# A change to a kernel

A Trainium2 kernel in raw Bass. Each change is traced through the code before it is run; then its result is given, and at the end why.

## The inputs

From the reference program:

~~~python
kernel_name = 'mk_xattn_ffn_d2_seqx_r4_08d087'
~~~

The reference program's inputs, by name, type and shape:

~~~text
x: float32 [8, 112, 256]
ctx_512: float32 [8, 375, 128]
L0_xattn_Wq: float32 [256, 256]
L0_xattn_bq: float32 [256]
L0_xattn_Wk: float32 [128, 256]
L0_xattn_bk: float32 [256]
L0_xattn_Wv: float32 [128, 256]
L0_xattn_bv: float32 [256]
L0_ffn_gate_W: float32 [8, 256]
L0_ffn_W_gate: float32 [8, 1024, 256]
L0_ffn_W_up: float32 [8, 1024, 256]
L0_ffn_W_down: float32 [8, 256, 1024]
L1_xattn_Wq: float32 [256, 256]
L1_xattn_bq: float32 [256]
L1_xattn_Wk: float32 [128, 256]
L1_xattn_bk: float32 [256]
L1_xattn_Wv: float32 [128, 256]
L1_xattn_bv: float32 [256]
L1_xattn_Wo: float32 [256, 256]
L1_xattn_bo: float32 [256]
L1_ffn_w1: float32 [8, 1024, 256]
L1_ffn_w2: float32 [8, 256, 512]
L1_ffn_router_w: float32 [8, 256]
~~~

## The kernel

This version passes the check below. Parts that the changes do not touch are left out, as marked.

~~~python
from contextlib import ExitStack
import concourse.bass as bass
from concourse import mybir
ALU = mybir.AluOpType
ACT = mybir.ActivationFunctionType
F32 = mybir.dt.float32
F16 = mybir.dt.float16
I32 = mybir.dt.int32
U32 = mybir.dt.uint32
AX = mybir.AxisListType
ds = bass.ds
B, T, D = 8, 112, 256
KEYS, C = 375, 128
KC, NKC = 125, 3
KD = D // 128
E = 8
TOPK = 2
HEADS, DK = 16, 16
HP = 4
NTOK = B * T
SLOTS = 128
TILES = (NTOK * TOPK + E * (SLOTS - 1)) // SLOTS
CPE = NTOK // SLOTS
FC = 256
PHASES = (1024 // FC, 512 // FC)
EW = KD * 2 * FC + (FC // 128) * D
WSCALE = 256.0
EPS = 1e-5
NB = 4
SINK_ITERS, SINK_EPS = 20, 0.05
SINK_SEGS = 3
SINK_TURNS = (SINK_ITERS - 2) // SINK_SEGS
assert SINK_SEGS * SINK_TURNS + 2 == SINK_ITERS
class Chain:
    def __init__(self, eng, sem):
        self.eng, self.sem, self.base, self.n = eng, sem, 0, 0
    def __call__(self, ins):
        self.n += 1
        ins.then_inc(self.sem, 1)
        self.eng.wait_ge(self.sem, self.base + self.n)
    def enter(self, i, per, start):
        self.base, self.n = start + i * per, 0
    def leave(self, per, trips, start):
        assert self.n == per, (self.n, per)
        self.base, self.n = start + trips * per, 0
    @property
    def now(self):
        return self.base + self.n
class Step:
    def __init__(self, i, k):
        self.i, self.k = i, k
    def __add__(self, n):
        return self.i * 4 + (self.k + n)
    @property
    def at(self):
        return self + 0
class Batch:
    def __init__(self, i, k):
        self.i, self.k = i, k
    def __add__(self, n):
        return Batch(self.i, self.k + n)
def count(b, per, n):
    if isinstance(b, Batch):
        assert b.k * per + n >= 0
        return b.i * (2 * per) + (b.k * per + n)
    return b * per + n
def parity(b):
    return (b.k if isinstance(b, Batch) else b) % 2
TAIL = {0: "rcT", 3: "wo", 12: "xnT2", 14: "logits"}
NEXT = {1: "v0", 5: "xnT1", 6: "v1", 7: "q", 8: "k0", 9: "k1", 10: "k2", 11: "k3"}
BOTH = {**TAIL, **NEXT}
def unit_count(b, kind, name):
    order = [kind[h] for h in sorted(kind)]
    if isinstance(b, Batch) or b in range(1, B):
        first = count(b, len(BOTH), 2 * len(NEXT) - len(BOTH))
    else:
        first = {-1: 0, 0: len(NEXT), B: B * len(BOTH) - len(TAIL)}[b]
    return first + order.index(name)
def norm_count(b, second):
    if second:
        return count(b, 2, 2 * B + 4) if isinstance(b, Batch) or b < B - 2 else 2 * B + b + B + 1
    return count(b, 2, 2 * B - 1) if isinstance(b, Batch) or b > 1 else 2 * B + b + 1
def unit_bank(kind, name):
    return 6 + [kind[h] for h in sorted(kind)].index(name) % 2
def slot3(h):
    return 1 if h == HEADS - 1 else h % 3
def before3(h):
    return {0: -4, 1: -1, 2: -2, HEADS - 1: HEADS - 3}.get(h, h - 3)
def build(nc, a):
    ctx = ExitStack()
    with ctx:
        def sb(name, shape, dt=F32):
            return ctx.enter_context(nc.sbuf_tensor(name, shape, dt))
        sems = {}
        def S(name):
            if name not in sems:
                sems[name] = ctx.enter_context(nc.semaphore(name))
            return sems[name]
        pb = [ctx.enter_context(nc.psum_tensor(f"bank{i}", [128, 512], F32)) for i in range(8)]
        pall = None
        xg_dram = nc.dram_tensor("expert_rows", [TILES * SLOTS, D], F32, kind="Internal").ap()
        ys_dram = nc.dram_tensor("expert_results", [TILES * SLOTS, D], F32, kind="Internal").ap()
# ... lines 103 to 113 left out
        bq0 = sb("bq0", [128, KD])
        bk0 = sb("bk0", [128, KD])
        bv0 = sb("bv0", [T, D])
        fold = sb("fold", [128, 2 * C + 4])
        wq1 = sb("wq1", [128, KD, HP * 128])
        wk1 = sb("wk1", [C, HP * 128])
        wv1 = sb("wv1", [C, D])
        wo1 = sb("wo1", [128, HP, D])
        bq1 = sb("bq1", [128, HP])
        bq1s = sb("bq1s", [128, HP])
        bk1 = sb("bk1", [128, HP])
        lowrow = sb("lowrow", [128, 1])
        bv1 = sb("bv1", [128, HP])
        bo1 = sb("bo1", [T, D])
        router = sb("router", [128, 2, KD, E])
# ... lines 129 to 174 left out
        REGION = 10752
        region = sb("region", [128, REGION])
        XT = TILES * KD * 128
# ... lines 178 to 182 left out
        def carve(p, *dims):
            n = 1
            for v in dims:
                n *= v
            v = region[0:p, at[0]:at[0] + n]
            at[0] += n
            assert at[0] <= REGION, at
            if len(dims) == 1:
                return v
            names = "abcd"[:len(dims)]
            return v.rearrange(f"p ({' '.join(names)}) -> p {' '.join(names)}",
                               **{k: d for k, d in zip(names[1:], dims[1:])})
        def carve16(p, *dims):
            n = 1
            for v in dims:
                n *= v
            v = carve(p, (n + 1) // 2).bitcast(F16)[:, 0:n]
            names = "abcd"[:len(dims)]
            return v.rearrange(f"p ({' '.join(names)}) -> p {' '.join(names)}",
                               **{k: d for k, d in zip(names[1:], dims[1:])})
        NP = 4
        probs = carve(T, NP, KEYS)
        both = at[0]
# ... lines 206 to 210 left out
        upd0 = carve(T, NB, D)
        wq0T = carve(128, KD, D)
        wk0T = carve(128, KD, C)
        wv0 = carve(C, D)
        at[0] = both
        kst = carve16(128, 2 * HP, KEYS)
# ... lines 217 to 220 left out
        qlo = carve16(128, 2 * HP, T)
        v1h = carve16(KC, 2 * NKC, HEADS, 2, DK)
        eThi = carve16(KC, 3, NKC * T)
        eTlo = carve16(KC, 3, NKC * T)
        rce = carve(T, HEADS * 2 * DK)
        rcT = carve(128, HP * T)
        catT = carve(128, HP * T)
        nb1 = carve(T, HEADS)
        rs1 = carve(T, 2, HEADS)
        rc1 = carve(T, HEADS)
        def bc(ap, shape):
            return ap.to_broadcast(shape) if hasattr(ap, "to_broadcast") else ap.broadcast(shape)
        block = ctx.enter_context(nc.Block())
        NPH = sum(PHASES)
        def w_src(c0):
            return a["wst"][:, c0]
        def rows_in(eng, lay):
            eng.wait_ge(S("scattered"), 16 * TOPK * B * (lay + 1))
            n = TILES // 3
            for part in range(3):
                eng.dma_start(yacc[:, part * n:(part + 1) * n, :],
                              xg_dram.rearrange("(s p) d -> p s d", p=SLOTS)[:, part * n:(part + 1) * n, :]
                              ).then_inc(S(f"rows_in{part}"), 16)
        def results(eng, lay):
            eng.wait_ge(S("y_acc"), TILES * sum(PHASES[:lay + 1]))
            eng.dma_start(ys_dram.rearrange("(s p) d -> p s d", p=SLOTS), yacc).then_inc(S("ys_out"), 16)
        @block.sync
        def _(sp):
            sp.dma_start(x[:], a["x"].rearrange("b t d -> t b d")).then_inc(S("x_in"), 16)
            for dst, src in ((wq0T, "wq0T"), (wk0T, "wk0T"), (wv0, "wv0"), (bq0, "bq0"), (bk0, "bk0"),
                             (bv0, "bv0"), (wq1, "wq1"), (wk1, "wk1"), (wv1, "wv1"), (wo1, "wo1"),
                             (bq1, "bq1"), (bk1, "bk1"), (bv1, "bv1"), (bo1, "bo1"), (router, "router"), (lowrow, "lowrow")):
                sp.dma_start(dst[:], a[src]).then_inc(S("weights_in"), 16)
            def ctx_in(i, u, wait):
                if wait is not None:
                    sp.wait_ge(S("k_sb"), wait * HP)
                sp.dma_start(ctT[:, u, :], a["ctxT"][:, ds(i * 2 + u, 1), :].rearrange("p o k -> p (o k)")
                             ).then_inc(S(f"ctx_in{u}"), 16)
            def ctx0_in(b):
                if b >= NB:
                    sp.wait_ge(S("z_ps"), b - NB + 1)
                sp.dma_start(ct0[:, b % NB, :], a["ctxT"][:, b, :]).then_inc(S(f"ctx0_in{b % NB}"), 16)
                sp.dma_start(ctN[:, b % NB, :, :], a["ctxN"][:, b, :, :]).then_inc(S(f"ctx0_in{b % NB}"), 16)
            def chunk_in(c, v, wait):
                if wait is not None:
                    sp.wait_ge(S("w_hi"), wait * 2)
                    sp.wait_ge(S("w_lo"), wait * 2)
                sp.dma_start(stage[:, v, :], a["wst"][:, ds(c, 1), :].rearrange("p o n -> p (o n)")
                             ).then_inc(S(f"w_in{v}"), 16)
            for b in range(NB):
                ctx0_in(b)
            for c in range(E // 2):
                chunk_in(c, c % 2, c - 1 if c >= 2 else None)
            for b in range(NB, B):
                ctx0_in(b)
            for c in range(E // 2, E):
                chunk_in(c, c % 2, c - 1)
            for u in range(2):
                ctx_in(0, u, None)
            rows_in(sp, 0)
            with sp.Fori(E // 2, (PHASES[0] + 1) * E // 2) as i:
                for v in range(2):
                    chunk_in(i * 2 + v, v, i * 2 + v - 1)
            results(sp, 0)
            with sp.Fori(1, 4) as i:
                for u in range(2):
                    ctx_in(i, u, i * 2 - 1 + u)
            rows_in(sp, 1)
            with sp.Fori((PHASES[0] + 1) * E // 2, NPH * E // 2) as i:
                for v in range(2):
                    chunk_in(i * 2 + v, v, i * 2 + v - 1)
            results(sp, 1)
            for b in range(0, B, 2):
                sp.wait_ge(S("x_done"), b + 2)
                sp.dma_start(a["out"][b:b + 2].rearrange("b t d -> t b d"), x[:, b:b + 2, :]
                             ).then_inc(S("out_done"), 16)
            sp.wait_ge(S("out_done"), 16 * B // 2)
        @block.gpsimd
        def _(pool):
# ... lines 300 to 322 left out
            def root(n, u):
                pool.wait_ge(S("var_ready"), n)
                pool.tensor_tensor(rstd[:, u, :], vare[:, u, :], mhalf[:], ALU.pow
                                   ).then_inc(S("rstd_ready"), 1)
            def widen(n):
                pool.wait_ge(S("rc_ready"), n)
                pool.tensor_tensor(rce[:].rearrange("p (h d) -> p h d", h=HEADS),
                                   rc1[:].unsqueeze(2).to_broadcast([T, HEADS, 2 * DK]),
                                   ones[0:T, 0:2 * DK].unsqueeze(1).to_broadcast([T, HEADS, 2 * DK]),
                                   ALU.mult).then_inc(S("rc_wide"), 1)
            def gather(b):
                for k in range(TOPK):
                    pool.indirect_dma_start(
                        out=yg[:, k, b, :], out_offset=None, in_=ys_dram,
                        in_offset=bass.IndirectOffsetOnAxis(ap=slot[:, k, b:b + 1], axis=0),
                    ).then_inc(S(f"gathered{b}"), 16)
            def q_halves(b):
                u = parity(b)
                pool.wait_ge(S("q_in"), count(b, 1, 1))
                pool.tensor_tensor(qhi[:, u * HP:(u + 1) * HP, :], qf[:], ones[:, 0:1].unsqueeze(2).to_broadcast(
                    [128, HP, T]), ALU.mult).then_inc(S("q_hi"), 1)
                pool.wait_ge(S("q_hi"), count(b, 1, 1))
                pool.tensor_tensor(qlo[:, u * HP:(u + 1) * HP, :], qf[:], qhi[:, u * HP:(u + 1) * HP, :],
                                   ALU.subtract).then_inc(S("q_sb"), 1)
            def k_halves(b, m):
                pool.wait_ge(S("k_in"), count(b, HP, m + 1))
                if isinstance(b, Batch) or b or m:
                    pool.wait_ge(S("k_sb"), count(b, HP, m))
                pool.tensor_tensor(kmh[:], kf[:, m, :], lowrow[:].to_broadcast([128, KEYS]), ALU.mult
                                   ).then_inc(S("k_hi"), 1)
                pool.wait_ge(S("k_hi"), count(b, HP, m + 1))
                pool.tensor_tensor(kst[:, parity(b) * HP + m, :], kf[:, m, :], kmh[:], ALU.subtract
                                   ).then_inc(S("k_sb"), 1)
            for lay in range(2):
# ... lines 357 to 388 left out
                for k in range(TOPK):
                    for b in range(B):
                        pool.indirect_dma_start(
                            out=xg_dram, out_offset=bass.IndirectOffsetOnAxis(ap=slot[:, k, b:b + 1], axis=0),
                            in_=xn[:, b, :], in_offset=None).then_inc(S("scattered"), 16)
                pool.wait_ge(S("ys_out"), 16 * (lay + 1))
                if lay == 1:
                    for b in range(B):
                        gather(b)
        def pipeline(A, Bf, Cf, extra=None, eng=None):
            def step(s, par):
                A(s, par, None)
                Bf(Step(s.i, s.k - 1) if isinstance(s, Step) else s - 1, 1 - par)
                Cf(Step(s.i, s.k - 2) if isinstance(s, Step) else s - 2, par)
            A(0, 0, 0)
            A(1, 1, 1)
            Bf(0, 0)
            for s in (2, 3):
                step(s, s % 2)
            with eng.Fori(0, 4) as i:
                for q in range(4):
                    step(Step(i, 4 + q), q % 2)
                    if extra is not None:
                        extra(i, q // 2, q % 2)
            step(TILES - 1, 0)
            last = TILES - 1
            Bf(last, last % 2)
            Cf(last - 1, (last - 1) % 2)
            Cf(last, last % 2)
        @block.tensor
        def _(pe):
            pe.wait_ge(S("weights_in"), 16 * 16)
            pe.wait_ge(S("const"), 7)
            pe.wait_ge(S("pool_step"), 4)
            f = pb[7]
            for k in range(KD):
                for e in range(KD):
                    pe.matmul(f[:, k * C:(k + 1) * C], wq0T[:, e, k * 128:(k + 1) * 128], wk0T[:, e, :],
                              start=(e == 0), stop=(e == KD - 1))
            for e in range(KD):
                pe.matmul(f[:, 2 * C:2 * C + 1], wk0T[:, e, :], bq0[:, e:e + 1], start=(e == 0), stop=(e == 1))
            for k in range(KD):
                for e in range(KD):
                    pe.matmul(f[:, 2 * C + 1 + k:2 * C + 2 + k], wq0T[:, e, k * 128:(k + 1) * 128],
                              bk0[:, e:e + 1], start=(e == 0), stop=(e == 1))
            for e in range(KD):
                last = pe.matmul(f[:, 2 * C + 3:2 * C + 4], bq0[:, e:e + 1].to_broadcast([128, 128]),
                                 bk0[:, e:e + 1], start=(e == 0), stop=(e == 1))
            for m in range(HP):
                last = pe.matmul(pb[6][0:T, 0:D], bv1[:, m:m + 1].to_broadcast([128, T]), wo1[:, m, :],
                                 start=(m == 0), stop=(m == HP - 1))
            last.then_inc(S("fold_ps"), 1)
            pe.wait_ge(S("fold_sb"), 1)
            def turn(lay, i, half):
                for u in range(NB):
                    n = i * (2 * NB) + (half * NB + u + 1)
                    pe.wait_ge(S("ln_ready"), n)
                    for k in range(KD):
                        last = pe.transpose(pb[u][:, k * T:(k + 1) * T], xnb[:, u, k * 128:(k + 1) * 128],
                                            ident[0:T, 0:T])
                    last.then_inc(S("xnT_ps"), 1)
            def route(lay, i):
                for u in range(NB):
                    pe.wait_ge(S("xnT_sb"), i * (2 * NB) + (NB + u + 1))
                    for k in range(KD):
                        last = pe.matmul(pb[u][0:T, 256:256 + E], xnT[:, u, k, :], router[:, lay, k, :],
                                         start=(k == 0), stop=(k == 1))
                    last.then_inc(S("logit_ps"), 1)
            with pe.Fori(0, B // NB) as i:
# ... lines 458 to 489 left out
                for u in range(NB):
                    n = i * NB + (u + 1)
                    pe.wait_ge(S("z_sb"), n)
                    pe.matmul(pb[u][0:T, 0:D], zT[:, u, :], wv0[:], start=True, stop=True
                              ).then_inc(S("o_ps"), 1)
                turn(0, i, 1)
                route(0, i)
            def routing(lay):
                if lay == 0:
                    pe.wait_ge(S("cmax_part"), 1)
                    pe.transpose(pb[0][0:E, 0:T], cc[:], ident[0:T, 0:T]).then_inc(S("cmaxT"), 1)
                    pe.wait_ge(S("cdiag_ready"), 1)
                    pe.matmul(pb[1][0:T, 0:E], ones[0:E, 0:T], cdiag[:], start=True, stop=True
                              ).then_inc(S("cmax_all"), 1)
                    def colsum(n):
                        pe.wait_ge(S("colpart"), n)
                        pe.matmul(pb[0][0:T, 0:E], ones[0:T, 0:T], cl[:], start=True, stop=True
                                  ).then_inc(S("colsum"), 1)
                    colsum(1)
                    colsum(2)
                    with pe.Fori(0, SINK_SEGS) as j:
                        for k in range(SINK_TURNS):
                            colsum(j * SINK_TURNS + (3 + k))
                pe.wait_ge(S("mask_ready"), lay + 1)
                rank = pb[2][0:T, 0:B * E]
                pe.matmul(rank, lower16[:], m1h[:].rearrange("p b e -> p (b e)"), start=True, stop=False)
                for b in range(B - 1):
                    later = B - 1 - b
                    pe.matmul(pb[2][0:T, (b + 1) * E:B * E].rearrange("p (b e) -> p b e", e=E), ones16[:],
                              msk[:, b:b + 1, :].to_broadcast([T, later, E]), start=False, stop=False)
                pe.matmul(rank, lower16[:], m2h[:].rearrange("p b e -> p (b e)"), start=False, stop=True)
                for b in range(B):
                    last = pe.matmul(pb[3][0:T, 0:E], ones16[:], msk[:, b, :], start=(b == 0),
                                     stop=(b == B - 1))
                last.then_inc(S("rank_ps"), 1)
            def experts(lay):
                for s in range(TILES):
                    g0 = lay * TILES + s
                    pe.wait_ge(S(f"rows_in{s // (TILES // 3)}"), 16 * (lay + 1))
                    if s >= 8:
                        pe.wait_ge(S("xT_sb"), g0 - 7)
                    for k in range(KD):
                        last = pe.transpose(pb[s % 8][:, k * 128:(k + 1) * 128],
                                            yacc[:, s, k * 128:(k + 1) * 128], ident[:])
                    last.then_inc(S("rows_turned"), 1)
                pe.wait_ge(S("xT_sb"), TILES * (lay + 1))
                pe.wait_ge(S("te_ready"), lay + 1)
                regs = [pe.alloc_register(f"expert_at{lay}{q}") for q in range(4)]
                def expert_at(s):
                    return regs[(s.k if isinstance(s, Step) else s) % 4]
                for p in range(PHASES[lay]):
                    ph = sum(PHASES[:lay]) + p
                    G = ph * TILES
                    w = ph % 2
                    pe.wait_ge(S("w_lo"), (ph + 1) * E * 2)
                    pe.wait_ge(S("w_hi"), (ph + 1) * E * 2)
                    def gate_up(s, par, first):
                        pe.reg_load(expert_at(s), te[0:1, ds(s + 0, 1)])
                        off = pe.snap(expert_at(s), min_val=0, max_val=(E - 1) * EW)
                        if first is None:
                            pe.wait_ge(S("h_ready"), s + (G - 1))
                        elif G:
# ... lines 552 to 559 left out
                    def st_at(st, s, k):
                        if isinstance(s, int):
                            return st[:, s, k, :]
                        return st[:, ds(s.at, 1), k, :].rearrange("p o n -> p (o n)")
                    def turn_h(s, par):
                        pe.wait_ge(S("h_ready"), s + (G + 1))
                        if G or not isinstance(s, int) or s >= 2:
                            pe.wait_ge(S("hT_lo"), s + (G - 1))
                        for k in range(FC // 128):
                            last = pe.transpose(pb[2 + par][:, k * 128:(k + 1) * 128],
                                                hh[:, par, k * 128:(k + 1) * 128], ident[:])
                        last.then_inc(S("hT_ps"), 1)
                    def down(s, par):
                        off = pe.snap(expert_at(s), min_val=0, max_val=(E - 1) * EW)
                        pe.wait_ge(S("hT_lo"), s + (G + 1))
                        if G or not isinstance(s, int) or s >= 2:
                            pe.wait_ge(S("y_acc"), s + (G - 1))
                        n = 0
                        for k in range(FC // 128):
                            for st, mvg in ((hThi, whi), (hThi, wlo), (hTlo, whi)):
                                last = pe.matmul(pb[4 + par][:, 0:D], st[:, par, k, :],
                                                 mvg[:, w, ds(off + KD * 2 * FC + k * D, D)],
                                                 start=(n == 0), stop=(n == 3 * (FC // 128) - 1))
                                n += 1
                        last.then_inc(S("y_ps"), 1)
                    pipeline(gate_up, turn_h, down, eng=pe)
            routing(0)
            experts(0)
            def taken(name, of):
                if name in ("xnT1", "xnT2"):
                    pe.wait_ge(S("xnT_sb"), norm_count(of, int(name == "xnT2")))
                elif name == "q":
                    pe.wait_ge(S("q_in"), count(of, 1, 1))
                elif name in ("v0", "v1"):
                    pe.wait_ge(S("v_sb"), count(of, 2, 1 + int(name == "v1")))
                elif name[0] == "k":
                    pe.wait_ge(S("k_in"), count(of, HP, int(name[1]) + 1))
                elif name == "rcT":
                    pe.wait_ge(S("rcT_sb"), count(of, 1, 1))
                elif name == "wo":
                    pe.wait_ge(S("wo_used"), count(of, 1, 1))
                else:
                    pe.wait_ge(S("la_ready"), count(of, 1, B + 1))
            def unit(b, kind, name, of):
# ... lines 604 to 619 left out
                elif name == "q":
                    pe.wait_ge(S("xnT_sb"), norm_count(of, 0))
                    for m in range(HP):
                        for k in range(KD):
                            last = pe.matmul(w[:, m * T:(m + 1) * T], wq1[:, k, m * 128:(m + 1) * 128],
                                             xnT[:, 0, k, :], start=(k == 0), stop=(k == 1))
                elif name in ("v0", "v1"):
# ... lines 627 to 665 left out
            def turn_p(b, h):
                pe.wait_ge(S("e_ready"), count(b, HEADS, h + 1))
                if isinstance(b, Batch) or b > 0 or h >= 2:
                    pe.wait_ge(S("eT_lo"), count(b, HEADS, h - 1))
                for j in range(NKC):
                    last = pe.transpose(pb[3 + h % 2][0:KC, j * T:(j + 1) * T],
                                        probs[:, h % NP, j * KC:(j + 1) * KC], ident[0:T, 0:T])
                last.then_inc(S("eT_ps"), 1)
            def values(b, h):
# ... lines 675 to 687 left out
                last.then_inc(S("av_ps"), 1)
            def heads(b, kind, first=False, final=False):
                for h in range(HEADS):
                    if h + 2 < HEADS:
# ... lines 692 to 718 left out
        def _(act):
            def xnT_out(lay, i, half):
                for u in range(NB):
                    n = i * (2 * NB) + (half * NB + u + 1)
                    act.wait_ge(S("xnT_ps"), n)
                    nc.scalar.copy(xnT[:, u, :, :].rearrange("p k t -> p (k t)"), pb[u][:, 0:KD * T]
                                   ).then_inc(S("xnT_sb"), 1)
                    if half:
                        nc.scalar.copy(xn[:, ds(i * NB + u, 1), :].rearrange("p o d -> p (o d)"), xnb[:, u, :]
                                       ).then_inc(S("xn_kept"), 1)
            def w_hi(c, v, m, half):
                act.wait_ge(S(f"w_in{v}"), m * 16 + 16)
                nc.scalar.mul(whi[:, c[0], ds(c[1] * EW + half * (EW // 2), EW // 2)],
                              stage[:, v, half * (EW // 2):(half + 1) * (EW // 2)], WSCALE
                              ).then_inc(S("w_hi"), 1)
            with act.Fori(0, B // NB) as i:
                def chunk_hi(c):
                    for half in range(2):
                        w_hi((0, i * (E // 2) + c), c % 2, i * 2 + c // 2, half)
# ... lines 738 to 754 left out
            def routing(lay):
                lv = la[:].rearrange("p b e -> p (b e)")
                pv = pi[:].rearrange("p b e -> p (b e)")
                n = S("act_in")
                if lay == 1:
                    act.wait_ge(n, 5 + 2 * 3 + 1)
                    nc.scalar.activation(pv, lv, ACT.Exp).then_inc(S("act_out"), 1)
                    return
                act.wait_ge(n, 1)
                nc.scalar.activation(pv, lv, ACT.Exp).then_inc(S("act_out"), 1)
                act.wait_ge(n, 2)
                nc.scalar.activation(rl[:], rr[:], ACT.Ln).then_inc(S("act_out"), 1)
                act.wait_ge(n, 3)
                nc.scalar.activation(pv, lv, ACT.Exp).then_inc(S("act_out"), 1)
                act.wait_ge(n, 4)
                nc.scalar.activation(cc[:], pb[0][0:T, 0:E], ACT.Ln).then_inc(S("act_out"), 1)
                act.wait_ge(n, 5)
                nc.scalar.activation(pv, lv, ACT.Exp).then_inc(S("act_out"), 1)
                with act.Fori(0, SINK_SEGS) as i:
                    act.wait_ge(n, i * 2 + 6)
                    nc.scalar.activation(rl[:], rr[:], ACT.Ln).then_inc(S("act_out"), 1)
                    nc.scalar.activation(tmp[:, 0, :], cc[:], ACT.Ln).then_inc(S("act_out"), 1)
                    act.wait_ge(n, i * 2 + 7)
                    nc.scalar.activation(pv, lv, ACT.Exp).then_inc(S("act_out"), 1)
            def experts(lay):
                for s in range(TILES):
                    g0 = lay * TILES + s
                    act.wait_ge(S("rows_turned"), g0 + 1)
                    nc.scalar.copy(xThi[:, s, :, :].rearrange("p k n -> p (k n)"), pb[s % 8][:, 0:KD * 128]
                                   ).then_inc(S("xT_hi"), 1)
                for p in range(PHASES[lay]):
                    ph = sum(PHASES[:lay]) + p
                    G = ph * TILES
                    def silu(s, par, first):
                        act.wait_ge(S("gu_ps"), s + (G + 1))
                        if first is None:
                            act.wait_ge(S("h_ready"), s + (G - 1))
                        elif G:
                            act.wait_ge(S("h_ready"), G)
                        nc.scalar.activation(sg[:, par, :], pb[par][:, 0:FC], ACT.Silu, scale=1.0 / WSCALE
                                             ).then_inc(S("silu_ready"), 1)
                    def hT_high(s, par):
                        act.wait_ge(S("hT_ps"), s + (G + 1))
                        if G or not isinstance(s, int) or s >= 2:
                            act.wait_ge(S("y_ps"), s + (G - 1))
                        nc.scalar.copy(hThi[:, par, :, :].rearrange("p k n -> p (k n)"), pb[2 + par][:, 0:FC]
                                       ).then_inc(S("hT_hi"), 1)
                    def split(i, v, half):
                        w_hi(((ph + 1) % 2, i * 2 + v), v, i + (ph + 1) * (E // 2), half)
                    pipeline(silu, hT_high, lambda s, par: None, split if ph + 1 < NPH else None, act)
# ... lines 805 to 833 left out
            def xn_of(b):
                if isinstance(b, Batch):
                    return xn[:, ds(b.i * 2 + b.k, 1), :].rearrange("p o d -> p (o d)")
                return xn[:, b, :]
            def exponent(b, h):
                act.wait_ge(S("nb1_ready"), count(b, HEADS, h + 1))
                nc.scalar.activation(probs[:, h % NP, :], pb[slot3(h)][0:T, 0:KEYS], ACT.Exp,
                                     bias=nb1[:, h:h + 1], accum_out=rs1[:, parity(b), h:h + 1]
                                     ).then_inc(S("e_ready"), 1)
            def eT_high(b, h):
                act.wait_ge(S("eT_ps"), count(b, HEADS, h + 1))
                if isinstance(b, Batch) or b > 0 or h >= 3:
                    act.wait_ge(S("av_ps"), count(b, HEADS, before3(h) + 1))
                nc.scalar.copy(eThi[:, slot3(h), :], pb[3 + h % 2][0:KC, 0:NKC * T]).then_inc(S("eT_hi"), 1)
            def heads(b, kind, first=False, final=False):
                for h in range(HEADS):
                    if h + 1 < HEADS:
                        exponent(b, h + 1)
                    elif not final:
                        exponent(b + 1, 0)
                    if h - 1 in kind:
                        unit(b, kind, kind[h - 1], b + 1 if kind[h - 1] in NEXT.values() else b + -1)
                    eT_high(b, h)
            for name in NEXT.values():
                unit(-1, NEXT, name, 0)
            exponent(0, 0)
            heads(0, NEXT, first=True)
            with act.Fori(0, (B - 2) // 2) as i:
                heads(Batch(i, 1), BOTH)
                heads(Batch(i, 2), BOTH)
            heads(B - 1, TAIL, final=True)
            for name in TAIL.values():
                unit(B, TAIL, name, B - 1)
            routing(1)
            experts(1)
        @block.vector
        def _(dve):
            ch = Chain(dve, S("dve_step"))
            dve.wait_ge(S("fold_ps"), 1)
            nc.vector.tensor_copy(fold[:], pb[7][:, 0:2 * C + 4]).then_inc(S("fold_sb"), 1)
            dve.wait_ge(S("fold_sb"), 1)
            dve.wait_ge(S("x_in"), 16)
            dve.wait_ge(S("weights_in"), 16 * 16)
            dve.wait_ge(S("const"), 7)
            dve.wait_ge(S("pool_step"), 5)
            ch(nc.vector.tensor_copy(lower16[:], lower[:]))
            ch(nc.vector.tensor_copy(ones16[:], ones[0:T, 0:T]))
            def carry(u):
                nc.vector.memset(carrier[:, u, :], 0.0)
            ch(nc.vector.scalar_tensor_tensor(bo1[:], pb[6][0:T, 0:D], 0.5, bo1[:], ALU.mult, ALU.add))
            ch(nc.vector.tensor_scalar(bq1s[:], bq1[:], DK ** -0.5, None, ALU.mult))
            def xb(i, u):
                return x[:, ds(i * NB + u, 1), :].rearrange("p o d -> p (o d)")
            def norm(lay, i, half):
                for u in range(NB):
                    n = i * (2 * NB) + (half * NB + u + 1)
                    carry(2 * u)
                    ch(nc.vector.bn_stats(stats[:, u, :], xb(i, u)))
                    carry(2 * u + 1)
                    ch(nc.vector.bn_aggr(mv[:, u, :], stats[:, u, :]))
                    nc.vector.tensor_scalar(vare[:, u, :], mv[:, u, 1:2], EPS, None, ALU.add
                                            ).then_inc(S("var_ready"), 1)
                for u in range(NB):
                    n = i * (2 * NB) + (half * NB + u + 1)
                    dve.wait_ge(S("rstd_ready"), n)
                    if half == 0:
                        kept = i * NB + 1
                        dve.wait_ge(S("xn_kept"), kept)
                    nc.vector.tensor_scalar(xnb[:, u, :], xb(i, u), mv[:, u, 0:1], rstd[:, u, :],
                                            ALU.subtract, ALU.mult).then_inc(S("ln_ready"), 1)
            def logits(lay, i):
                for u in range(NB):
                    dve.wait_ge(S("logit_ps"), i * NB + (u + 1))
                    nc.vector.tensor_scalar(la[:, ds(i * NB + u, 1), :].rearrange("p o e -> p (o e)"),
                                            pb[u][0:T, 256:256 + E], -1.0 / SINK_EPS if lay == 0 else 1.0,
                                            None, ALU.mult).then_inc(S("la_ready"), 1)
            def w_lo(w, e, chunk, v, m, half):
                at = ds(e * EW + half * (EW // 2), EW // 2)
                dve.wait_ge(S(f"w_in{v}"), m * 16 + 16)
                dve.wait_ge(S("w_hi"), chunk * 2 + (1 + half))
                nc.vector.scalar_tensor_tensor(wlo[:, w, at], stage[:, v, half * (EW // 2):(half + 1) * (EW // 2)],
                                               WSCALE, whi[:, w, at], ALU.mult, ALU.subtract
                                               ).then_inc(S("w_lo"), 1)
            per = NB * (2 * 2 + 2 + 2)
            start = ch.now
            with dve.Fori(0, B // NB) as i:
                def chunk_lo(c):
                    for half in range(2):
                        w_lo(0, i * (E // 2) + c, i * (E // 2) + c, c % 2, i * 2 + c // 2, half)
                ch.enter(i, per, start)
                norm(0, i, 0)
                for u in range(NB):
                    n = i * NB + (u + 1)
                    dve.wait_ge(S("a_ps"), n)
                    nc.vector.tensor_scalar(qbk[:, u, :], pb[u][0:T, 400:401], fold[0:T, 2 * C + 3:2 * C + 4],
                                            None, ALU.add).then_inc(S("qbk_ready"), 1)
                for u in range(NB):
                    n = i * NB + (u + 1)
# ... lines 932 to 944 left out
                for u in range(NB):
# ... lines 946 to 948 left out
                    ch(nc.vector.scalar_tensor_tensor(upd0[:, u, :], pb[u][0:T, 0:D], rc0[:, u, :], bv0[:],
                                                      ALU.mult, ALU.add))
                    nc.vector.tensor_tensor(xb(i, u), xb(i, u), upd0[:, u, :], ALU.add).then_inc(S("x_upd"), 1)
                dve.wait_ge(S("x_upd"), i * NB + NB)
                norm(0, i, 1)
# ... lines 954 to 957 left out
            def v3(t):
                return t[:]
            def over_e(t):
                return t[:].unsqueeze(2).to_broadcast([T, B, E])
            def over_b(t):
                return t.unsqueeze(1).to_broadcast([T, B, E])
            def routing(lay):
                a_in, a_out = S("act_in"), S("act_out")
                if lay == 0:
                    ch(nc.vector.tensor_reduce(rr[:], la[:], AX.X, ALU.max))
                    nc.vector.tensor_tensor(la[:], la[:], over_e(rr), ALU.subtract).then_inc(a_in, 1)
                    dve.wait_ge(a_out, 1)
                    nc.vector.tensor_reduce(rr[:], pi[:], AX.X, ALU.add).then_inc(a_in, 1)
                    dve.wait_ge(a_out, 2)
                    ch(nc.vector.tensor_tensor(la[:], la[:], over_e(rl), ALU.subtract))
# ... lines 973 to 989 left out
                    def sink_turn(n):
                        ch(nc.vector.tensor_tensor(tmp[:], pi[:], over_b(cc[:]), ALU.mult))
                        ch(nc.vector.tensor_reduce(rl[:], tmp[:], AX.X, ALU.add))
                        ch(nc.vector.reciprocal(rr[:], rl[:]))
                        ch(nc.vector.tensor_tensor(tmp[:], pi[:], over_e(rr), ALU.mult))
                        nc.vector.tensor_reduce(cl[:], tmp[:].rearrange("p b e -> p e b"), AX.X, ALU.add
                                                ).then_inc(S("colpart"), 1)
                        dve.wait_ge(S("colsum"), n)
                        ch(nc.vector.reciprocal(cc[:], pb[0][0:T, 0:E]))
# ... lines 999 to 1001 left out
                    with dve.Fori(0, SINK_SEGS) as j:
# ... lines 1003 to 1007 left out
                        ch(nc.vector.tensor_tensor(la[:], la[:], over_e(rl), ALU.add))
                        nc.vector.tensor_tensor(la[:], la[:], over_b(tmp[:, 0, :]), ALU.add).then_inc(a_in, 1)
                        dve.wait_ge(a_out, j * 3 + 8)
                        ch(nc.vector.memset(cc[:], 1.0))
# ... lines 1012 to 1022 left out
                for k, hot in enumerate((m1h, m2h)):
# ... lines 1024 to 1030 left out
                    if k == 0:
                        ch(nc.vector.scalar_tensor_tensor(pi[:], hot[:], -2.0, pi[:], ALU.mult, ALU.add))
                nc.vector.tensor_tensor(msk[:], m1h[:], m2h[:], ALU.add).then_inc(S("mask_ready"), 1)
                dve.wait_ge(S("rank_ps"), lay + 1)
                ch(nc.vector.tensor_copy(cl[:], pb[3][0:T, 0:E]))
# ... lines 1036 to 1056 left out
            def experts(lay):
                for s in range(TILES):
                    g0 = lay * TILES + s
                    dve.wait_ge(S("xT_hi"), g0 + 1)
                    nc.vector.tensor_tensor(xTlo[:, s, :, :].rearrange("p k n -> p (k n)"),
                                            pb[s % 8][:, 0:KD * 128],
                                            xThi[:, s, :, :].rearrange("p k n -> p (k n)"), ALU.subtract
                                            ).then_inc(S("xT_sb"), 1)
                for p in range(PHASES[lay]):
                    ph = sum(PHASES[:lay]) + p
                    G = ph * TILES
                    def product(s, par, first):
                        dve.wait_ge(S("silu_ready"), s + (G + 1))
                        if first is None:
                            dve.wait_ge(S("hT_ps"), s + (G - 1))
                        elif G:
                            dve.wait_ge(S("hT_ps"), G)
                        nc.vector.scalar_tensor_tensor(hh[:, par, :], pb[par][:, FC:2 * FC], 1.0 / WSCALE,
                                                       sg[:, par, :], ALU.mult, ALU.mult
                                                       ).then_inc(S("h_ready"), 1)
                    def hT_low(s, par):
                        dve.wait_ge(S("hT_hi"), s + (G + 1))
                        nc.vector.tensor_tensor(hTlo[:, par, :, :].rearrange("p k n -> p (k n)"),
                                                pb[2 + par][:, 0:FC],
                                                hThi[:, par, :, :].rearrange("p k n -> p (k n)"), ALU.subtract
                                                ).then_inc(S("hT_lo"), 1)
                    def add(s, par):
                        dve.wait_ge(S("y_ps"), s + (G + 1))
                        to = yacc[:, s, :] if isinstance(s, int) else yacc[:, ds(s.at, 1), :].rearrange("p o d -> p (o d)")
                        if p == 0:
                            ins = nc.vector.tensor_scalar(to, pb[4 + par][:, 0:D], 1.0 / WSCALE, None, ALU.mult)
                        else:
                            ins = nc.vector.scalar_tensor_tensor(to, pb[4 + par][:, 0:D], 1.0 / WSCALE, to,
                                                                 ALU.mult, ALU.add)
                        ins.then_inc(S("y_acc"), 1)
                    def split(i, v, half):
                        w_lo((ph + 1) % 2, i * 2 + v, i * 2 + (v + (ph + 1) * E), v, i + (ph + 1) * (E // 2), half)
                    pipeline(product, hT_low, add, split if ph + 1 < NPH else None, dve)
            def combine(lay, b):
                dve.wait_ge(S(f"gathered{b}"), 16 * TOPK * (lay + 1))
                ch(nc.vector.scalar_tensor_tensor(x[:, b, :], yg[:, 0, b, :], wtop[:, lay, 0, b:b + 1],
                                                  x[:, b, :], ALU.mult, ALU.add))
                ins = nc.vector.scalar_tensor_tensor(x[:, b, :], yg[:, 1, b, :], wtop[:, lay, 1, b:b + 1],
                                                     x[:, b, :], ALU.mult, ALU.add)
                if lay == 0:
                    ch(ins)
                else:
                    ins.then_inc(S("x_done"), 1)
            routing(0)
            experts(0)
            combine(0, 0)
            def x_of(b):
                if isinstance(b, Batch):
                    return x[:, ds(b.i * 2 + b.k, 1), :].rearrange("p o d -> p (o d)")
                return x[:, b, :]
            def spread(b, u, part):
                if part == 0:
                    carry(2 * u)
                    nc.vector.bn_stats(stats[:, u, :], x_of(b)).then_inc(S("stats_ready"), 1)
                elif part == 1:
                    dve.wait_ge(S("stats_ready"), norm_count(b, u) + (-2 * B))
                    carry(2 * u + 1)
                    nc.vector.bn_aggr(mv[:, u, :], stats[:, u, :]).then_inc(S("mean_ready"), 1)
                else:
                    dve.wait_ge(S("mean_ready"), norm_count(b, u) + (-2 * B))
                    nc.vector.tensor_scalar(vare[:, u, :], mv[:, u, 1:2], EPS, None, ALU.add
                                            ).then_inc(S("var_ready"), 1)
            def normal(b, second):
                dve.wait_ge(S("rstd_ready"), norm_count(b, second))
                nc.vector.tensor_scalar(xnb[:, second, :], x_of(b), mv[:, second, 0:1], rstd[:, second, :],
                                        ALU.subtract, ALU.mult).then_inc(S("ln_ready"), 1)
            def unit(b, kind, name, of):
                n = unit_count(b, kind, name)
# ... lines 1130 to 1132 left out
                if name == "q":
                    dve.wait_ge(S("unit_ps"), n + 1)
                    nc.vector.scalar_tensor_tensor(
                        qf[:], w[:, 0:HP * T].rearrange("p (m t) -> p m t", t=T), DK ** -0.5,
                        bq1s[:].unsqueeze(2).to_broadcast([128, HP, T]), ALU.mult, ALU.add
                        ).then_inc(S("q_in"), 1)
                elif name in ("v0", "v1"):
# ... lines 1140 to 1150 left out
                elif name == "wo":
                    dve.wait_ge(S("unit_ps"), n + 1)
                    nc.vector.tensor_tensor(upd[:, 0, :], w[0:T, 0:D], bo1[:], ALU.add).then_inc(S("wo_used"), 1)
                    dve.wait_ge(S("wo_used"), count(of, 1, 1))
                    ch(nc.vector.tensor_tensor(x_of(of), x_of(of), upd[:, 0, :], ALU.add))
# ... lines 1156 to 1160 left out
            def maximum(b, h):
                dve.wait_ge(S("ss_ps"), count(b, HEADS, h + 1))
                nc.vector.tensor_reduce(nb1[:, h:h + 1], pb[slot3(h)][0:T, 0:KEYS], AX.X, ALU.max,
                                        negate=True).then_inc(S("nb1_ready"), 1)
            def eT_low(b, h):
                dve.wait_ge(S("eT_hi"), count(b, HEADS, h + 1))
                nc.vector.tensor_tensor(eTlo[:, slot3(h), :], pb[3 + h % 2][0:KC, 0:NKC * T],
                                        eThi[:, slot3(h), :], ALU.subtract).then_inc(S("eT_lo"), 1)
            def over_sums(b):
                dve.wait_ge(S("e_ready"), count(b, HEADS, HEADS))
                nc.vector.reciprocal(rc1[:], rs1[:, parity(b), :]).then_inc(S("rc_ready"), 1)
            def heads(b, kind, first=False, final=False):
                for h in range(HEADS):
                    name = kind.get(h - 1)
# ... lines 1175 to 1224 left out
_SHAPES = {}
def kernel(**inputs):
# ... lines 1227 to 1230 left out
    def chunks(w, k):
        return w.reshape(k, 128, -1).transpose(1, 0, 2)
    def pad_heads(w):
        r = w.reshape(w.shape[0], HEADS, DK)
        return np.concatenate([r, r], axis=2).reshape(w.shape[0], 2 * HEADS * DK)
# ... lines 1236 to 1272 left out
    for name, v in arr.items():
        v = np.ascontiguousarray(v)
        arrays[f"in_{name}"] = v
        aps[name] = nc.dram_tensor(f"in_{name}", v.shape, mybir.dt.from_np(v.dtype), kind="ExternalInput").ap()
    aps["out"] = nc.dram_tensor("out_x", (B, T, D), F32, kind="ExternalOutput").ap()
# ... lines 1278 to 1281 left out
~~~

## The check

Each version is built for the chip and then run in the instruction-level simulator with its race detector on. The run must end, and the outputs must be finite and agree with the reference within bounds. A version can fail by a data race, a semaphore race, a deadlock, NaN or inf, wrong values, a read of memory that it has not written, or a refusal by the build. The simulator fills memory that was never written with NaN and refuses most reads of bytes that still belong to an earlier tile.

## Change 1, to the kernel above

~~~diff
--- before.py
+++ after.py
@@ -26,6 +26,7 @@
 EW = KD * 2 * FC + (FC // 128) * D
 WSCALE = 256.0
 EPS = 1e-5
+ROW_PARTS = 7
 NB = 4
 SINK_ITERS, SINK_EPS = 20, 0.05
 SINK_SEGS = 3
@@ -236,8 +237,8 @@
             return a["wst"][:, c0]
         def rows_in(eng, lay):
             eng.wait_ge(S("scattered"), 16 * TOPK * B * (lay + 1))
-            n = TILES // 3
-            for part in range(3):
+            n = TILES // ROW_PARTS
+            for part in range(ROW_PARTS):
                 eng.dma_start(yacc[:, part * n:(part + 1) * n, :],
                               xg_dram.rearrange("(s p) d -> p s d", p=SLOTS)[:, part * n:(part + 1) * n, :]
                               ).then_inc(S(f"rows_in{part}"), 16)
@@ -247,10 +248,12 @@
         @block.sync
         def _(sp):
             sp.dma_start(x[:], a["x"].rearrange("b t d -> t b d")).then_inc(S("x_in"), 16)
-            for dst, src in ((wq0T, "wq0T"), (wk0T, "wk0T"), (wv0, "wv0"), (bq0, "bq0"), (bk0, "bk0"),
-                             (bv0, "bv0"), (wq1, "wq1"), (wk1, "wk1"), (wv1, "wv1"), (wo1, "wo1"),
-                             (bq1, "bq1"), (bk1, "bk1"), (bv1, "bv1"), (bo1, "bo1"), (router, "router"), (lowrow, "lowrow")):
-                sp.dma_start(dst[:], a[src]).then_inc(S("weights_in"), 16)
+            first = ((wq0T, "wq0T"), (wk0T, "wk0T"), (bq0, "bq0"), (bk0, "bk0"), (wv0, "wv0"), (bv0, "bv0"),
+                     (router, "router"))
+            later = ((wq1, "wq1"), (wk1, "wk1"), (wv1, "wv1"), (wo1, "wo1"), (bq1, "bq1"), (bk1, "bk1"),
+                     (bv1, "bv1"), (bo1, "bo1"), (lowrow, "lowrow"))
+            for dst, src in first:
+                sp.dma_start(dst[:], a[src]).then_inc(S("attn0_in"), 16)
             def ctx_in(i, u, wait):
                 if wait is not None:
                     sp.wait_ge(S("k_sb"), wait * HP)
@@ -269,6 +272,8 @@
                              ).then_inc(S(f"w_in{v}"), 16)
             for b in range(NB):
                 ctx0_in(b)
+            for dst, src in later:
+                sp.dma_start(dst[:], a[src]).then_inc(S("attn1_in"), 16)
             for c in range(E // 2):
                 chunk_in(c, c % 2, c - 1 if c >= 2 else None)
             for b in range(NB, B):
@@ -417,7 +422,7 @@
             Cf(last, last % 2)
         @block.tensor
         def _(pe):
-            pe.wait_ge(S("weights_in"), 16 * 16)
+            pe.wait_ge(S("attn0_in"), 16 * 7)
             pe.wait_ge(S("const"), 7)
             pe.wait_ge(S("pool_step"), 4)
             f = pb[7]
@@ -434,9 +439,6 @@
             for e in range(KD):
                 last = pe.matmul(f[:, 2 * C + 3:2 * C + 4], bq0[:, e:e + 1].to_broadcast([128, 128]),
                                  bk0[:, e:e + 1], start=(e == 0), stop=(e == 1))
-            for m in range(HP):
-                last = pe.matmul(pb[6][0:T, 0:D], bv1[:, m:m + 1].to_broadcast([128, T]), wo1[:, m, :],
-                                 start=(m == 0), stop=(m == HP - 1))
             last.then_inc(S("fold_ps"), 1)
             pe.wait_ge(S("fold_sb"), 1)
             def turn(lay, i, half):
@@ -525,7 +527,7 @@
             def experts(lay):
                 for s in range(TILES):
                     g0 = lay * TILES + s
-                    pe.wait_ge(S(f"rows_in{s // (TILES // 3)}"), 16 * (lay + 1))
+                    pe.wait_ge(S(f"rows_in{s // (TILES // ROW_PARTS)}"), 16 * (lay + 1))
                     if s >= 8:
                         pe.wait_ge(S("xT_sb"), g0 - 7)
                     for k in range(KD):
@@ -583,6 +585,11 @@
                                 n += 1
                         last.then_inc(S("y_ps"), 1)
                     pipeline(gate_up, turn_h, down, eng=pe)
+            pe.wait_ge(S("attn1_in"), 16 * 9)
+            for m in range(HP):
+                last = pe.matmul(pb[6][0:T, 0:D], bv1[:, m:m + 1].to_broadcast([128, T]), wo1[:, m, :],
+                                 start=(m == 0), stop=(m == HP - 1))
+            last.then_inc(S("bv_ps"), 1)
             routing(0)
             experts(0)
             def taken(name, of):
@@ -873,15 +880,13 @@
             nc.vector.tensor_copy(fold[:], pb[7][:, 0:2 * C + 4]).then_inc(S("fold_sb"), 1)
             dve.wait_ge(S("fold_sb"), 1)
             dve.wait_ge(S("x_in"), 16)
-            dve.wait_ge(S("weights_in"), 16 * 16)
+            dve.wait_ge(S("attn0_in"), 16 * 7)
             dve.wait_ge(S("const"), 7)
             dve.wait_ge(S("pool_step"), 5)
             ch(nc.vector.tensor_copy(lower16[:], lower[:]))
             ch(nc.vector.tensor_copy(ones16[:], ones[0:T, 0:T]))
             def carry(u):
                 nc.vector.memset(carrier[:, u, :], 0.0)
-            ch(nc.vector.scalar_tensor_tensor(bo1[:], pb[6][0:T, 0:D], 0.5, bo1[:], ALU.mult, ALU.add))
-            ch(nc.vector.tensor_scalar(bq1s[:], bq1[:], DK ** -0.5, None, ALU.mult))
             def xb(i, u):
                 return x[:, ds(i * NB + u, 1), :].rearrange("p o d -> p (o d)")
             def norm(lay, i, half):
@@ -1102,6 +1107,9 @@
                     ch(ins)
                 else:
                     ins.then_inc(S("x_done"), 1)
+            dve.wait_ge(S("bv_ps"), 1)
+            ch(nc.vector.scalar_tensor_tensor(bo1[:], pb[6][0:T, 0:D], 0.5, bo1[:], ALU.mult, ALU.add))
+            ch(nc.vector.tensor_scalar(bq1s[:], bq1[:], DK ** -0.5, None, ALU.mult))
             routing(0)
             experts(0)
             combine(0, 0)
~~~

### Trace

1. The hunks, in diff order.
 - Constant `ROW_PARTS = 7`.
 - `rows_in`: the load of `yacc` from `xg_dram` goes from 3 parts to `ROW_PARTS`. Semaphores `rows_in0` to `rows_in6`.
 - SP preamble: the weight list becomes `first` on `attn0_in`; `later` on `attn1_in` is issued after the first four `ctx0_in`.
 - PE preamble: waits for `attn0_in` at `16 * 7`. The `bv1`/`wo1` matmul into `pb[6]` leaves the fold group.
 - PE `experts`: the part index becomes `s // (TILES // ROW_PARTS)`.
 - PE before `routing(0)`: wait for `attn1_in` at `16 * 9`, the moved matmul, and a `bv_ps` increment.
 - DVE preamble: waits for `attn0_in`; the `bo1` and `bq1s` instructions leave.
 - DVE before `routing(0)`: wait for `bv_ps`, then those two instructions.

2. Row parts. `TILES = (896*2 + 8*127)//128 = 2808//128 = 21`. Each part has `n = 21//7 = 3` tiles, and seven parts cover 0 to 20 with no remainder. On PE, s=0 waits on `rows_in0`, s=2 on `rows_in0`, s=3 on `rows_in1`, s=10 on `rows_in3` and s=20 on `rows_in6`. Part 3 writes tiles 9 to 11, which includes 10. Each index names the part that carries that tile.

3. Can increments from different DMAs meet a `rows_in` wait? Each name gets one DMA per layer, so it is 16 after layer 0 and 32 after layer 1; the waits are `16 * (lay + 1)`. The Trainium skill's DMA page warns that two in-flight DMAs sharing a semaphore can satisfy an intermediate count. Here the layer 1 DMA is issued after `scattered` reaches 512, and also after `results(sp, 0)` in SP's order, which waits for `y_acc` at 21*4 = 84. Those adds follow matmuls that follow all seven waits in PE's transposes. So the first 16 are complete before the second DMA is issued.

4. Is a `yacc` write by DVE in `add` ordered after parts 3 to 6? `add` waits for `y_ps`, which PE increments only after its transpose loop has waited on all seven names. The layer 1 reload of `yacc` must follow the read by `results(sp, 0)`: `scattered` for layer 1 comes from Pool, whose loop has `pool.wait_ge(S("ys_out"), 16 * (lay + 1))` at the end of layer 0. The part count does not enter that chain.

5. Weight counts. The old list has 16 entries. `first` holds `wq0T, wk0T, bq0, bk0, wv0, bv0, router`, which is 7 and 112. `later` holds `wq1, wk1, wv1, wo1, bq1, bk1, bv1, bo1, lowrow`, which is 9 and 144. 7 + 9 = 16, with no name lost. Both waits demand the complete total of their semaphore, so no intermediate count is relied on.

6. Early readers. The PE fold reads `wq0T`, `wk0T`, `bq0` and `bk0`. The first loop reads `wv0` and `router` on PE and `bv0` on DVE. All are in `first`, and both PE and DVE wait for 112 before any of them.

7. Late readers.
 - PE reads `bv1` and `wo1` after `pe.wait_ge(S("attn1_in"), 16 * 9)`, and `wq1` in unit "q" later still.
 - DVE reads `bo1` and `bq1` with no `attn1_in` wait of its own. It waits for `bv_ps` at 1, incremented by a matmul issued after PE's wait for 144, so every `later` DMA has landed.
 - Pool reads `lowrow` in `k_halves` behind `k_in`, which follows k units fed by PE after the same wait.
 - The readers of `bk1` in the units lie partly in unprinted lines; unit PSUM results come from PE after its wait.

8. Does any printed line still wait for `weights_in`? The two printed waits are both replaced. Some Pool and ACT lines are left out, and nothing about them is assumed. A surviving wait there would never be met; no printed line shows one.

9. Fold completion. `last` for `fold_ps` is now the final `bq0`/`bk0` matmul into column `2*C+3`. The Trainium skill's TensorE page says matmuls start and complete in program order, so the increment covers all earlier `pb[7]` writes. DVE then copies only `pb[7]`. `pb[6]` is no longer read there.

10. Is `pb[6]` free at the new place? The loop lines 458 to 489 are left out, so some use of `pb[6]` inside the loop is possible. The end of the loop still orders it: `o_ps` needs `z_sb`; `x_upd` needs `o_ps`; the half 1 `ln_ready` needs `dve.wait_ge(S("x_upd"), i * NB + NB)`; `xnT_sb` follows that, and PE `route` waits for it, up to 1*8 + 8 = 16. Attention evacuations that feed `z_sb` therefore precede the new matmul.

11. Bank hand-over after the matmul. Four matmuls, start at m=0 and stop at m=3, write 256 fp32 columns of one bank, 1 KiB, then `bv_ps` rises. DVE reads `pb[6]` and `ch` waits for that instruction. PE enters `routing(0)` on banks 0 to 3 and cannot reach `experts` tile s=6, which writes `pb[6]`, until `mask_ready`, which DVE increments after the moved read. ACT's one PSUM read in routing uses bank 0, so no engine meets another on `pb[6]`.

12. `Chain` arithmetic. Two `ch` calls leave the preamble, so `start = ch.now` drops from 4 to 2. `per` is NB*8 = 32, unchanged, and the trip bases become 2 and 34. The two calls then continue the count before `routing(0)`. The `leave` line is left out; `enter` takes `start` by name. `la` was written without `ch` in `logits`, but the moved instructions touch only `bo1`, `bq1`, `bq1s` and `pb[6]`, and `la`'s writes keep whatever wait follows the loop.

13. Deadlock test. On SP the `later` DMAs sit after `ctx0_in(0..3)`, which has no wait for b < 4, and before the first `chunk_in` that waits (c=2). Nothing PE does late is needed to issue them. DVE waits for `bv_ps` after finishing its loop, and PE needs nothing of DVE later than its loop results to reach the matmul. No cycle appears.

14. Are the values and consumers of the moved results intact? `bo1` is first read in unit "wo" and `bq1s` in unit "q", both on DVE after `combine(0, 0)`, hence after the `ch` waits. The formulas and operands are unchanged, with one PSUM input on VectorE. Six extra semaphores net is small against the 256 on the core, of which some are reserved.

15. Weighing. No fault was found on the printed lines. The riskiest new access is DVE's read of `bo1` and `pb[6]`, closed by `dve.wait_ge(S("bv_ps"), 1)` behind PE's `pe.wait_ge(S("attn1_in"), 16 * 9)`. The residue is an unprinted user of `weights_in` or of a layer 1 bias. The forecast is a pass.

Verdict before the run: it passes the check (chance of passing: 88 in 100).

### Result

The version passed the check.

## Why change 1 passed

A near version failed with a data race:

~~~text
PsumBankConflict: PSUM bank conflict (core 0): PE WRITE(bank6) and the earlier DVE READ(bank6) both use PSUM bank 6, partitions 0-31, and nothing orders them: the earlier instruction is DVE instruction #359 and engine PE is only synchronized with DVE instructions through #358.
[cut]
~~~

From that version to this one:

~~~diff
--- before.py
+++ after.py
@@ -1108,8 +1108,8 @@
                 else:
                     ins.then_inc(S("x_done"), 1)
-            routing(0)
             dve.wait_ge(S("bv_ps"), 1)
             ch(nc.vector.scalar_tensor_tensor(bo1[:], pb[6][0:T, 0:D], 0.5, bo1[:], ALU.mult, ALU.add))
             ch(nc.vector.tensor_scalar(bq1s[:], bq1[:], DK ** -0.5, None, ALU.mult))
+            routing(0)
             experts(0)
             combine(0, 0)
~~~

The riskiest spot is PSUM bank 6 after the bias product moved next to `routing(0)`. PE writes `pb[6]` and raises `bv_ps`; DVE then reads `pb[6][0:T, 0:D]` into `bo1`. The next printed PE write of that bank is in `experts`, the transpose into `pb[s % 8]` at s=6, and the `if s >= 8` wait on `xT_sb` does not cover s=6.

What keeps it right is that the DVE read stands before DVE's `routing(0)`. PE's own `routing(0)` waits for `mask_ready`, which DVE increments later than that read, and the read is wrapped in `ch`, so DVE itself waits for its completion before going on. PE therefore meets the bank only after the read.

In the near version `routing(0)` came first on DVE, so the read followed the `mask_ready` increment that PE waits for before `experts(0)`. Its message says a PE write to bank 6 follows an earlier DVE read, with PE synchronized only through #358, one short of #359. That reaches past `mask_ready`, after which DVE still issues the copy into `cl`, but stops before the read. The message does not name the lines. The moved lines are the only difference and `bo1` holds their only read of `pb[6]`, so the read is that one; the write is the s=6 transpose, since the next one, at s=14, waits for an `xT_sb` count that DVE reaches only after the read. The deciding rule, that two engines' accesses to one bank and quadrant must be ordered, is in the message and on the Trainium skill's PSUM page.

On a chip. No chip run of this version is shown, and a pass in the simulator leaves that open.

The trace in hindsight. The forecast was right. Step 11 decided it: it names the s=6 write to `pb[6]` and closes it with `mask_ready`, the order the near version lost. The counts hold. Step 12 says `start = ch.now` "drops from 4 to 2" and bases are "2 and 34"; the printed calls do give 4 and 2, with bases 2 and 34. Step 14's "Six extra semaphores net" is right: four more `rows_in` names, plus `attn0_in`, `attn1_in` and `bv_ps`, less `weights_in`, is six. Steps 7, 8, 10 and 12 rested partly on left-out lines; the pass settles, for the simulator, the doubts over a surviving `weights_in` wait and a layer 1 bias.

To carry over. When a PSUM read is moved across a phase on one engine, find the next access to that bank by each other engine and check that what it waits for proves the read complete.
